# A change to a kernel

A Trainium2 kernel in raw Bass for eight cores. Each change is traced through the code before it is run; then its result is given, and at the end why.

## The inputs

From the reference program:

~~~python
kernel_name = 'mk_adaln_d1_jaxref_r8_7ec6e3'
~~~

The reference program's inputs, by name, type and shape, before any split over the cores:

~~~text
L0_attn_hidden_states: float32 [4, 1024, 256]
L0_attn_W_qkv: float32 [256, 8192]
L0_attn_W_z: float32 [256, 4096]
L0_attn_W_b: float32 [256, 32]
L0_attn_W_a: float32 [256, 32]
L0_attn_conv_w: float32 [8192, 4]
L0_attn_conv_b: float32 [8192]
L0_attn_dt_bias: float32 [32]
L0_attn_A_log: float32 [32]
L0_attn_norm_gamma: float32 [128]
L0_attn_W_out: float32 [4096, 256]
L0_ffn_w_gate_up: float32 [2048, 256]
L0_ffn_w_down: float32 [256, 1024]
L0_c: float32 [4, 256]
L0_wmod: float32 [256, 1536]
~~~

## The kernel

This version passes the check below. Parts that the changes do not touch are left out, as marked.

~~~python
from contextlib import ExitStack
from typing import NamedTuple
import numpy as np
import concourse.bass as bass
from concourse import mybir
F32 = mybir.dt.float32
BF16 = mybir.dt.bfloat16
ALU = mybir.AluOpType
ACT = mybir.ActivationFunctionType
CORES = 8
P = 128
BATCH, SEQ, D = 4, 1024, 256
KH, VH = 16, 32
C = 128
NC = 4
TOK = C * NC
HALVES = SEQ // TOK
NCC = HALVES * NC
KD = D // P
KEY_DIM = KH * P
# ... lines 21 to 23 left out
NI = INTER // P
NU = 2 * NC
BL = 32
NBL = C // BL
SB = 16
NSB = C // SB
SOLVE_OPS = 2 * (SB - 1)
# ... lines 31 to 36 stand in the diff
VEC = (0, 1, 3, 4)
ITEMS = HALVES * KH
POOL_SETUP = 14
WC = KD * 2 * P + 2 * D
class Item(NamedTuple):
    n: int
    @property
    def full(self):
        return self.n % HALVES == 1
    @property
    def f(self):
        return self.n // HALVES
    @property
    def k(self):
        return self.n // HALVES
    @property
    def p(self):
        return self.n % 2
    @property
    def w(self):
        return self.f % 2
    @property
    def r(self):
        return self.n % RING
    @property
    def l(self):
        return self.n % 3
    @property
    def m(self):
        return self.n // 2
    @property
    def half(self):
        return self.n % HALVES
    @property
    def first(self):
        return 0 if self.full else 1
    def before(self, of_prefix, of_full):
        return of_prefix * (self.n - self.f) + of_full * self.f
    def part(self, i):
        return self.before(3, 4) + i - self.first + 1
    def tap(self, i, j):
        return self.before(9, 12) + 3 * (i - self.first) + j
def adaln_block(nc, x, has_prefix, w_qkv, w_ba_in, w_c, conv_in, dt_bias, a_log, gamma, w_gu, w_down, cond, w_mod, out):
    ctx = ExitStack()
    def sb(name, shape, dt=F32):
        return ctx.enter_context(nc.sbuf_tensor(name, shape, dt))
    def sem(name):
        return ctx.enter_context(nc.semaphore(name))
    def need(eng, sem, value):
        if value > 0:
            eng.wait_ge(sem, value)
    with ctx:
        mask_incl = sb("mask_incl", [P, P])
        mask_after = sb("mask_after", [P, P])
        ident = sb("ident", [P, P])
# ... lines 92 to 97 left out
        conv_par = sb("conv_par", [P, KH, 4, 5])
        w_ba = sb("w_ba", [P, KD, 2 * VH])
        dt_b = sb("dt_b", [P, VH])
        neg_exp_a = sb("neg_exp_a", [P, VH])
# ... lines 102 to 107 left out
        ht = [sb(f"ht{t}", [P, KD, TOK]) for t in range(HALVES)]
        stats = sb("stats", [P, NCC + NC, 6])
        mean_var = sb("mean_var", [P, NCC + NC, 2])
        rstd = sb("rstd", [P, NCC + NC])
        table = sb("table", [P, 5, NCC, VH])
        states = sb("states", [P, KH, 2 * P])
        tails = sb("tails", [P, KH, 4, TAIL])
# ... lines 115 to 119 left out
        kt = [sb(f"kt{r}", [P, TOK]) for r in range(RING)]
        ktok = [sb(f"ktok{r}", [P, NC, P]) for r in range(RING)]
        pt = [sb(f"pt{r}", [P, NU, C]) for r in range(RING)]
        vs_all = sb("vs", [P, RING, NU, P])
        vs = [vs_all[:, r, :, :] for r in range(RING)]
        sca = [sb(f"sca{r}", [P, 8 * NC]) for r in range(RING)]
        lt = [sb(f"lt{l}", [P, NU, C]) for l in range(3)]
# ... lines 127 to 133 stand in the diff
        vt = sb("vt", [P, 2, TOK])
        ff_th = vt
        dec = sb("dec", [P, NU, C])
        kkm = sb("kkm", [P, NC, C])
        kqm = sb("kqm", [P, NC, C])
        ss = sb("ss", [P, 2 * NC])
        sums = sb("sums", [P, 2 * NC])
# ... lines 141 to 157 left out
        ssq = sb("ssq", [P, 2, 2])
        rr = sb("rr", [P, 2, 2])
        gt = sb("gt", [P, 2, P])
        got = sb("got", [P, 2, P])
        def flat(t):
            return t[:, :, :].rearrange("p a b -> p (a b)")
# ... lines 164 to 170 stand in the diff
        wgu_t = flat(cv_th).rearrange("p (k o) -> p k o", k=KD)
        wd_t = flat(raw)[:, 0:NI * D].rearrange("p (i d) -> p i d", i=NI)
        cond_rows = tmpq
        gate_sign = flat(lt[2])[:, 0:2 * D].rearrange("p (g d) -> p g d", g=2)
        au, th_b = (flat(lt[2])[:, 512 + i * NCC * VH:512 + (i + 1) * NCC * VH].rearrange("p (c h) -> p c h", c=NCC)
                    for i in range(2))
        a_abs, a_exp = (flat(kqm)[:, i * NCC * VH:(i + 1) * NCC * VH].rearrange("p (c h) -> p c h", c=NCC) for i in range(2))
# ... lines 178 to 183 stand in the diff
        X, Q, V, J = R = [ctx.enter_context(nc.psum_tensor(name, [P, 512], F32)) for name in ("x_", "q_", "v_", "j_")]
        names = """pool_setup in_small in_cond in_wmod in_x0 in_x1 in_x1_again in_ffn in_conv scratch_zero bank_zero
# ... lines 186 to 194 stand in the diff
        t16_ready q0_done q0_ready t32_done t32_ready
        mdiag t64_diag q1_done q1_ready m12_done t21_done m12_ready t21_ready q2_done q2_ready m2_done minv_ready
        s_masked ks_done qs_done r_ready tq_ready w_done ue_ready u_ready su_done pu_done s_upd o_ready
        z_done z_ready sg_ready og_ready sq_acc rr_eps rr_ready gt_ready gtr_done got_ready y_done"""
        S = {n: sem(n) for n in names.split()}
        wa_in, wc_in = [S["wa0"], S["wa1"]], [S["wc0"], S["wc1"]]
        def slots(slot):
            def item(n):
                return Item(n) if 0 <= n < ITEMS else None
            for t in range(ITEMS + 5):
                slot(*(item(t - stage) for stage in range(6)))
        def full(item):
            return item is not None and item.full
        def unit(h, c):
            return h * NC + c
        def scalar_of(a, which, c, h):
            return table[:, which, a.half * NC + c, 2 * a.k + h:2 * a.k + h + 1]
        block = ctx.enter_context(nc.Block())
        @block.sync
        def _(sp):
            sp.dma_start(xp, x[0]).then_inc(S["in_x0"], 16)
            sp.dma_start(cond_t[:, :], cond).then_inc(S["in_cond"], 16)
            sp.dma_start(w_mods, w_mod).then_inc(S["in_wmod"], 16)
            sp.dma_start(xt, x[1]).then_inc(S["in_x1"], 16)
            sp.dma_start(w_ba[:, :, :], w_ba_in).then_inc(S["in_small"], 16)
            with nc.allow_non_contiguous_dma(reason="small vectors, once"):
                sp.dma_start(gamma_c[:, :], gamma.rearrange("(p a) -> p a", a=1)).then_inc(S["in_small"], 16)
                sp.dma_start(prefix_flag[:, :], has_prefix).then_inc(S["in_small"], 16)
            sp.dma_start(dt_b[:, :], dt_bias.rearrange("(a h) -> a h", a=1).to_broadcast([P, VH])).then_inc(S["in_small"], 16)
            sp.dma_start(neg_exp_a[:, :], a_log.rearrange("(a h) -> a h", a=1).to_broadcast([P, VH])).then_inc(S["in_small"], 16)
            def load_wa(a):
                need(sp, S["proj_done"], (a.n - 1) * 4)
                sp.dma_start(wa[a.p][:, :, :], w_qkv[a.k]).then_inc(wa_in[a.p], 16)
            load_wa(Item(0))
            sp.dma_start(conv_par[:, :, :, :], conv_in).then_inc(S["in_conv"], 16)
            sp.wait_ge(S["pool_setup"], POOL_SETUP)
            sp.dma_start(t_scr, minv[0][0:NU * NBL, :, :].rearrange("p u i -> p (u i)")).then_inc(S["scratch_zero"], 16)
            sp.wait_ge(S["scratch_zero"], 16)
            def diagonal(b):
# ... lines 234 to 239 stand in the diff
                need(sp, S["lb_in"], n * 32)
                for b in range(NBL):
                    sp.dma_start(l_scr.rearrange("(u b) (j i) -> b j u i", b=NBL, i=BL)[b],
                                 lt[s.l][diagonal(b), :, diagonal(b)]).then_inc(S["lb_out"], 16)
                sp.wait_ge(S["lb_out"], (n + 1) * 16 * NBL)
                need(sp, S["solve_step"], (n - 1) * SOLVE_OPS)
                for half in range(2):
                    ps, hs = half_blocks(half)
                    sp.dma_start(blocks[s.p][ps, :].rearrange("u (j i) -> u j i", i=SB),
                                 l_scr.rearrange("u (j i) -> u j i", i=BL)[:, hs, hs]).then_inc(S["lb_in"], 16)
            def solved_back(v):
                n = v.n
                sp.wait_ge(S["solve_step"], (n + 1) * SOLVE_OPS)
                need(sp, S["t16_in"], n * 16)
                for half in range(2):
                    ps, hs = half_blocks(half)
                    sp.dma_start(t_scr.rearrange("u (c i) -> u c i", i=BL)[:, hs, hs],
                                 tinv[v.p][ps, :].rearrange("u (c i) -> u c i", i=SB)).then_inc(S["tb_out"], 16)
                sp.wait_ge(S["tb_out"], (n + 1) * 32)
                need(sp, S["t16_ready"], n)
                need(sp, S["t32_done"], n)
                sp.dma_start(t16t[:, :, :], t_scr.rearrange("(u b) (c i) -> (b c) u i", b=NBL, i=BL)).then_inc(S["t16_in"], 16)
            def load_wc(d):
                need(sp, S["y_done"], (d.f - 1) * NC)
                sp.dma_start(wc[d.w][:, :], w_c[d.k]).then_inc(wc_in[d.w], 16)
            def slot(a, s, v, d, c, o):
                if v is not None:
# ... lines 267 to 272 stand in the diff
                    blocks_out(a)
            slots(slot)
            sp.wait_ge(S["silu_done"], 7 * KH)
            sp.dma_start(wgu_t, w_gu).then_inc(S["in_ffn"], 16)
            sp.dma_start(wd_t, w_down).then_inc(S["in_ffn"], 16)
            sp.wait_ge(S["pu_done"], (KH - 1) * NC)
            sp.dma_start(xt, x[1]).then_inc(S["in_x1_again"], 16)
            sp.wait_ge(S["out_stored"], 16)
        @block.gpsimd
        def _(pool):
# ... lines 283 to 289 left out
            setup(pool.memset(ident[:, :], 0.0))
            setup(pool.memset(ones[:, :], 1.0), True)
            setup(pool.affine_select(out=ident[:, :], in_=ident[:, :], compare_op=ALU.not_equal, fill=1.0,
                                     base=0, pattern=[[-1, P]], channel_multiplier=1))
            for m in (mask_incl, mask_after):
                setup(pool.memset(m[:, :], 1.0))
            setup(pool.memset(eye_blocks[:, :], 0.0), True)
            setup(pool.affine_select(out=mask_incl[:, :], in_=mask_incl[:, :], compare_op=ALU.is_ge, fill=0.0,
                                     base=0, pattern=[[1, P]], channel_multiplier=-1))
            setup(pool.affine_select(out=mask_after[:, :], in_=mask_after[:, :], compare_op=ALU.is_gt, fill=0.0,
# ... lines 300 to 312 left out
            for t in range(HALVES):
                deviations(t, t * NC, (t + 1) * NC)
            pool.wait_ge(S["thb_ready"], 1)
            pool.tensor_scalar(table[:, BETA, :, :], th_b[:, :, :], 0.5, 0.5, ALU.mult, ALU.add).then_inc(S["beta_ready"], 1)
            pool.wait_ge(S["beta_ready"], 1)
            pool.wait_ge(S["g_ready"], 1)
            pool.wait_ge(S["exp_ready"], 2)
            pool.wait_ge(S["in_small"], 16 * 5)
            def head(a):
                pool.wait_ge(S["conv_tap"], a.before(9, 12))
                if a.full:
                    pool.wait_ge(S["tail_saved"], a.k + 1)
# ... lines 325 to 337 stand in the diff
                                   ALU.mult, ALU.mult).then_inc(S["tail_saved"], 1)
            def key_scalars(s):
                n, r = s.n, s.r
                base = n * 8
                pool.wait_ge(S["ssk_ready"], n * NC + NC)
                need(pool, S["ue_ready"], (n - 3) * NU)
# ... lines 344 to 358 left out
                cs = slice(s.half * NC, (s.half + 1) * NC)
                for h in range(2):
                    pool.tensor_tensor(sca[r][:, NAA + h * NC:NAA + (h + 1) * NC], rk2[:, 2 * NC:3 * NC],
                                       table[:, BETA, cs, 2 * s.k + h], ALU.mult).then_inc(S["sc_ready"], 1)
                pool.wait_ge(S["sc_ready"], n * 2 + 2)
                for h in range(2):
                    pool.tensor_tensor(sca[r][:, NAR + h * NC:NAR + (h + 1) * NC], sca[r][:, NAA + h * NC:NAA + (h + 1) * NC],
                                       table[:, EXP_REST, cs, 2 * s.k + h], ALU.mult).then_inc(S["scal_k"], 1)
            def query_scalars(s):
# ... lines 368 to 378 left out
                cs = slice(s.half * NC, (s.half + 1) * NC)
                for h in range(2):
                    pool.tensor_tensor(sca[r][:, EGQ + h * NC:EGQ + (h + 1) * NC], sca[r][:, RQ:RQ + NC],
                                       table[:, EXP_G, cs, 2 * s.k + h], ALU.mult).then_inc(S["scq_ready"], 1)
# ... lines 383 to 411 left out
            def slot(a, s, v, d, c, o):
                if full(o):
                    step(o, 3)
                if a is not None:
                    head(a)
                if full(c):
# ... lines 418 to 424 stand in the diff
                    mask_state(c)
                if a is not None and not a.full:
                    save_tail(a)
                if full(c):
                    step(c, 1)
                if a is not None:
# ... lines 431 to 438 left out
            deviations(HALVES, NCC, NCC + NC)
        @block.scalar
        def _(act):
# ... lines 442 to 444 left out
            act.activation(neg_exp_a[:, :], neg_exp_a[:, :], ACT.Exp).then_inc(S["a_decay"], 1)
            def modulate(t, dst, banks, v):
                act.wait_ge(S["mod_ready"], 3)
                for k in range(KD):
                    act.wait_ge(S["ht_psum"], t * KD + k + 1)
                    act.activation(dst[:, k, :], banks[k][:, :], ACT.Identity, bias=mod_t[:, v, k:k + 1],
                                   scale=mod_t[:, v + 1, k:k + 1]).then_inc(S["ht_ready"], 1)
            for t in range(HALVES):
                modulate(t, ht[t], R[2 * t:2 * t + 2], 0)
            ba = PB[0][:, :].rearrange("p (c h) -> p c h", c=NCC)
            act.wait_ge(S["ba_done"], 1)
            act.wait_ge(S["au_ready"], 1)
            act.activation(th_b[:, :, :], ba[:, :, 0:VH], ACT.Tanh, scale=0.5).then_inc(S["thb_ready"], 1)
            act.activation(a_abs, au[:, :, :], ACT.Abs).then_inc(S["abs_ready"], 1)
            act.wait_ge(S["abs_ready"], 1)
            act.activation(a_exp, a_abs, ACT.Exp, scale=-1.0).then_inc(S["aexp_ready"], 1)
# ... lines 461 to 463 left out
            act.wait_ge(S["cum_done"], 1)
            act.activation(table[:, EXP_G:EXP_ALL, :, :].rearrange("p e c h -> p (e c h)"), PB[1][:, :], ACT.Exp
                           ).then_inc(S["exp_ready"], 1)
            act.activation(table[:, EXP_ALL, :, :].rearrange("p c h -> p (c h)"), R[2][:, 0:NCC * VH], ACT.Exp
                           ).then_inc(S["exp_ready"], 1)
            act.wait_ge(S["in_conv"], 16)
            def evacuate(a, i):
                act.wait_ge(S["proj_done"], a.n * 4 + i + 1)
                if a.n > 0:
                    front = Item(a.n - 1)
                    act.wait_ge(S["silu_done"], front.part(max(i, front.first)))
                    if i == 0:
                        act.wait_ge(S["tail_saved"], a.n - a.f)
                if i < a.first:
                    act.activation(raw[:, i, TOK:TOK + TAIL], PB[i % 2][:, 0:TAIL], ACT.Copy).then_inc(S["raw_in"], 1)
                    return
# ... lines 480 to 491 stand in the diff
                act.wait_ge(S["conv_tap"], a.tap(i, 3))
                act.activation(th[:, i, :], cv[:, i, :], ACT.Tanh, scale=0.5).then_inc(S["th_ready"], 1)
            def k_rows(s):
                n = s.n
                act.wait_ge(S["kt_done"], n + 1)
                need(act, S["su_done"], (n - 3) * NC)
                act.activation(ktok[s.r][:, :, :], PB[1][:, :].rearrange("p (c i) -> p c i", c=NC), ACT.Copy
# ... lines 499 to 505 left out
            def k_products(s):
                act.wait_ge(S["kk_done"], s.n + 1)
                need(act, S["lt_ready"], s.n * NU)
                act.activation(kkm[:, :, :], PB[0][:, :].rearrange("p (c i) -> p c i", c=NC), ACT.Copy
                               ).then_inc(S["kkm_ready"], 1)
            def q_sums(s):
                act.wait_ge(S["qt_done"], s.f + 1)
                need(act, S["scal_q"], s.f * 3)
                for c in range(NC):
                    act.activation(squares[:, :, :], PB[0][:, c * P:(c + 1) * P].rearrange("p (a b) -> p a b", a=NC), ACT.Square,
                                   accum_out=sums[:, c:c + 1]).then_inc(S["ssq_ready"], 1)
                    act.wait_ge(S["ssq_ready"], s.f * NC + c + 1)
            def v_rows(s, h):
# ... lines 519 to 522 left out
                for c in range(NC):
                    act.activation(vs[r][:, unit(h, c), :], PB[h][:, c * P:(c + 1) * P], ACT.Copy,
                                   scale=sca[r][:, NK + c:NK + c + 1]).then_inc(S["vs_ready"], 1)
            def blocks_of(bank, rows=slice(0, P)):
                return bank[rows, 0:NU * BL].rearrange("p (u i) -> p u i", u=NU)
            def joined32(d):
                act.wait_ge(S["t32_done"], d.n + 1)
                need(act, S["q1_done"], d.n)
                act.activation(t32[:, :, :], blocks_of(J), ACT.Copy).then_inc(S["t32_ready"], 1)
# ... lines 532 to 537 left out
            def coupling32(d):
                act.wait_ge(S["q1_done"], d.n + 1)
                need(act, S["t21_done"], d.n)
                act.activation(q1s[:, :, :], blocks_of(J), ACT.Copy).then_inc(S["q1_ready"], 1)
            def joined64(d):
                act.wait_ge(S["m12_done"], d.n + 1)
                for b in range(2):
                    lo, mid = 64 * b, 64 * b + BL
                    act.activation(minv[d.p][lo:mid, :, mid:mid + BL], blocks_of(J, slice(lo, mid)), ACT.Copy
                                   ).then_inc(S["m12_ready"], 1)
            def lower64(d):
                act.wait_ge(S["t21_done"], d.n + 1)
                act.activation(t64[BL:64, :, 0:BL], blocks_of(J, slice(BL, 64)), ACT.Copy).then_inc(S["t21_ready"], 1)
            def couplings64(d):
                act.wait_ge(S["q2_done"], d.n + 1)
                act.activation(q2s[64:P, :, :], J[64:P, :].rearrange("p (u i) -> p u i", u=NU), ACT.Copy
                               ).then_inc(S["q2_ready"], 1)
            def joined128(d):
                act.wait_ge(S["m2_done"], d.n + 1)
                act.activation(minv[d.p][0:64, :, 64:P], J[0:64, :].rearrange("p (u i) -> p u i", u=NU), ACT.Copy
# ... lines 558 to 571 left out
            def new_values(c, j):
# ... lines 573 to 576 left out
                for h in range(2):
                    e = NAR + h * NC + j
                    act.activation(us_end[:, h, :], X[:, (2 + h) * P:(3 + h) * P], ACT.Copy, scale=sca[c.r][:, e:e + 1]
                                   ).then_inc(S["ue_ready"], 1)
                if c.full:
                    need(act, S["pu_done"], c.f * NC + j)
                    for h in range(2):
                        e = NAA + h * NC + j
                        act.activation(us[:, h, :], X[:, (2 + h) * P:(3 + h) * P], ACT.Copy, scale=sca[c.r][:, e:e + 1]
# ... lines 586 to 598 left out
            def slot(a, s, v, d, c, o):
# ... lines 600 to 619 left out
                if c is not None:
                    new_values(c, 3)
                if full(c):
                    decayed_q(c, 3)
                if a is not None:
                    tanh(a, 1)
                if d is not None:
# ... lines 627 to 638 stand in the diff
                    flush(o, 3)
                if full(c):
                    flush(c, 0)
                    square_sums(c, 2)
                if a is not None:
                    k_products(a)
                if d is not None:
# ... lines 646 to 673 left out
            modulate(HALVES, ht[1], R[0:2], 2)
            for i in range(NI):
                bank = PB[0] if i % 2 == 0 else R[2]
# ... lines 677 to 682 left out
        def _(dve):
            def layernorm(src, dst, t):
# ... lines 685 to 691 left out
                for c in range(NC):
                    e = t * NC + c
                    dve.tensor_scalar(dst[:, c, :], src[:, c, :], mean_var[:, e, 0:1], rstd[:, e:e + 1], ALU.subtract, ALU.mult
# ... lines 695 to 706 left out
            for t, (name, src) in enumerate((("in_x0", xp), ("in_x1", xt))):
                dve.wait_ge(S[name], 16)
                layernorm(src, hn[t], t)
# ... lines 710 to 717 left out
            ba = PB[0][:, :].rearrange("p (c h) -> p c h", c=NCC)
            dve.wait_ge(S["ba_done"], 1)
            dve.tensor_tensor(au[:, :, :], ba[:, :, VH:2 * VH], dt_b[:, :].unsqueeze(1).to_broadcast([P, NCC, VH]), ALU.add
                              ).then_inc(S["au_ready"], 1)
            dve.wait_ge(S["aln_ready"], 1)
            dve.wait_ge(S["au_ready"], 1)
            dve.scalar_tensor_tensor(out=au[:, :, :], in0=au[:, :, :], scalar=0.0, in1=a_ln,
                                     op0=ALU.max, op1=ALU.add).then_inc(S["g_mul"], 1)
            dve.wait_ge(S["g_mul"], 1)
# ... lines 727 to 732 stand in the diff
            dve.wait_ge(S["gate_step"], 1)
            dve.tensor_scalar(gate_sign[:, :, :], gate_sign[:, :, :], -1.0, None, ALU.add).then_inc(S["gate_step"], 1)
            dve.wait_ge(S["gate_step"], 2)
            dve.tensor_tensor(gate_b[:, :, :], rows, gate_sign[:, :, :], ALU.mult).then_inc(S["gate_step"], 1)
            dve.wait_ge(S["gate_step"], 3)
            dve.scalar_tensor_tensor(out=gate_b[:, :, :], in0=gate_b[:, :, :], scalar=GATE_MIN, in1=gate_sign[:, :, :],
                                     op0=ALU.max, op1=ALU.mult).then_inc(S["gate_step"], 1)
            dve.tensor_reduce(out=ident_bl[:, :], in_=ident[:, :].rearrange("p (b c) -> p c b", c=BL), op=ALU.add,
                              axis=mybir.AxisListType.X).then_inc(S["eye_ready"], 1)
            dve.wait_ge(S["eye_ready"], 1)
            dve.tensor_copy(q0s[:, :, :], ident_bl[:, :].unsqueeze(1).to_broadcast([P, NU, BL])).then_inc(S["eye_ready"], 1)
            dve.tensor_reduce(out=second_half[:, :], in_=ident_bl[:, SB:BL], op=ALU.add, axis=mybir.AxisListType.X
# ... lines 745 to 748 left out
            def taps(a, lo, hi):
                for step in range(max(lo, 3 * a.first), hi):
                    i, j = step // TAIL, step % TAIL + 1
                    if j == 1:
                        dve.wait_ge(S["raw_in"], a.n * 4 + i + 1)
                        dve.wait_ge(S["conv_start"], a.part(i))
                        dve.wait_ge(S["head_ready"], a.n + 1)
                    else:
                        dve.wait_ge(S["conv_tap"], a.tap(i, j - 1))
                    dve.scalar_tensor_tensor(out=cv[:, i, :], in0=raw[:, i, TAIL - j:TAIL - j + TOK],
                                             scalar=conv_par[:, a.k, i, j:j + 1], in1=cv[:, i, :], op0=ALU.mult, op1=ALU.add
                                             ).then_inc(S["conv_tap"], 1)
            def silu(s, i):
# ... lines 762 to 771 left out
                dve.wait_ge(S["th_ready"], s.part(i))
                dve.scalar_tensor_tensor(out=dst, in0=th[:, i, :], scalar=1.0, in1=cv[:, i, :],
                                         op0=ALU.add, op1=ALU.mult).then_inc(S["silu_done"], 1)
            def mask_kq(s):
                dve.wait_ge(S["kq_done"], s.f + 1)
                dve.tensor_tensor(kqm[:, :, :], PB[1][:, :].rearrange("p (c i) -> p c i", c=NC),
                                  mask_incl[:, :].unsqueeze(1).to_broadcast([P, NC, C]), ALU.mult).then_inc(S["kqm_ready"], 1)
            def systems(s, h):
# ... lines 780 to 786 stand in the diff
                    u, e = unit(h, c), NAA + h * NC + c
                    dve.scalar_tensor_tensor(out=lt[s.l][:, u, :], in0=kkm[:, c, :], scalar=sca[s.r][:, e:e + 1],
                                             in1=dec[:, u, :], op0=ALU.mult, op1=ALU.mult).then_inc(S["lt_ready"], 1)
            def products(s, h):
                dve.wait_ge(S["kqm_ready"], s.f + 1)
                need(dve, S["pu_done"], (s.f - 1) * NC)
                us_ = slice(h * NC, (h + 1) * NC)
                dve.tensor_tensor(pt[s.r][:, us_, :], kqm[:, :, :], dec[:, us_, :], ALU.mult).then_inc(S["pt_ready"], 1)
            def solve(v, lo, hi):
# ... lines 796 to 802 left out
                for e in range(lo, hi):
                    j = e // 2
                    rows, cols = SB - 1 - j, j + 1
                    need(dve, S["solve_step"], base + e)
                    prod = solve_tmp[:, 0:rows * cols].rearrange("p (c i) -> p c i", i=rows)
                    if e % 2 == 0:
                        coef = block[:, j * SB + j + 1:(j + 1) * SB].unsqueeze(1).to_broadcast([NU * NSB, cols, rows])
                        row = inv[:, 0:cols, j:j + 1].to_broadcast([NU * NSB, cols, rows])
                        dve.tensor_tensor(prod, coef, row, ALU.mult).then_inc(S["solve_step"], 1)
                    else:
                        rest = inv[:, 0:cols, j + 1:SB]
# ... lines 814 to 819 left out
            def couplings16(d):
                dve.wait_ge(S["q0_done"], d.n + 1)
                dve.scalar_tensor_tensor(out=q0s[:, :, 0:SB], in0=J[:, 0:NU * SB].rearrange("p (u i) -> p u i", u=NU),
                                         scalar=second_half[:, 0:1],
                                         in1=ident_bl[:, 0:SB].unsqueeze(1).to_broadcast([P, NU, SB]), op0=ALU.mult, op1=ALU.add
                                         ).then_inc(S["q0_ready"], 1)
            def turned32(d):
                dve.wait_ge(S["t32_ready"], d.n + 1)
                need(dve, S["w_done"], (d.n - 1) * NC)
                for b in range(NBL):
                    blk = slice(b * BL, (b + 1) * BL)
                    dve.transpose(minv[d.p][blk, :, blk], J[blk, 0:NU * BL].rearrange("p (u i) -> p u i", u=NU)
                                  ).then_inc(S["mdiag"], 1)
            def right_side(c, j, h):
# ... lines 834 to 837 left out
                dve.scalar_tensor_tensor(out=rn[:, h, :], in0=X[:, h * P:(h + 1) * P],
                                         scalar=scalar_of(c, EXP_G, j, h), in1=vs[c.r][:, unit(h, j), :],
                                         op0=ALU.mult, op1=ALU.subtract).then_inc(S["r_ready"], 1)
            def state(c, j):
                dve.wait_ge(S["su_done"], c.n * NC + j + 1)
                for h in range(2):
                    st = states[:, c.k, h * P:(h + 1) * P]
                    dve.scalar_tensor_tensor(out=st, in0=st, scalar=scalar_of(c, EXP_ALL, j, h),
                                             in1=X[:, h * P:(h + 1) * P], op0=ALU.mult, op1=ALU.add
# ... lines 847 to 970 left out
            def gated_add(dst, src, banks, gate, half_sem, done_sem):
                for i in range(2):
                    dve.tensor_tensor(y_tmp[:, 2 * i:2 * i + 2, :], banks[i][:, :].rearrange("p (c d) -> p c d", c=2),
                                      gate_b[:, gate, :].unsqueeze(1).to_broadcast([P, 2, D]), ALU.mult).then_inc(half_sem, 1)
# ... lines 975 to 977 left out
            dve.wait_ge(S["y_done"], KH * NC)
# ... lines 979 to 982 left out
            layernorm(x1, hn[0], HALVES)
            for i in range(NI):
                gate, up = (PB[0], PB[1]) if i % 2 == 0 else (R[2], R[3])
# ... lines 986 to 996 left out
        def _(pe):
            mm = pe.matmul
            def to_channels(t, src, banks):
                pe.wait_ge(S["hn_ready"], t * NC + NC)
                for k in range(KD):
                    for c in range(NC):
                        last = pe.transpose(banks[k][:, c * P:(c + 1) * P], src[:, c, k * P:(k + 1) * P], ident[:, :])
                    last.then_inc(S["ht_psum"], 1)
# ... lines 1005 to 1007 left out
            for i, v in enumerate(VEC):
                for hh in range(KD):
                    o = i * KD + hh
                    for k in range(KD):
                        last = mm(Y[0][:, o:o + 1], w_mods[:, k, v * D + hh * P:v * D + (hh + 1) * P], cond_silu[:, k:k + 1],
                                  start=(k == 0), stop=(k == KD - 1))
            last.then_inc(S["mod_done"], 1)
            to_channels(0, hn[0], R[0:2])
            pe.wait_ge(S["rows_ready"], KD)
            for i, v in enumerate((2, 5)):
                for k in range(KD):
                    last = mm(Y[1][:, i * D:(i + 1) * D], cond_rows[:, k, :], w_mods[:, k, v * D:(v + 1) * D],
                              start=(k == 0), stop=(k == KD - 1))
            last.then_inc(S["gates_done"], 1)
            to_channels(1, hn[1], R[2:4])
            pe.wait_ge(S["in_small"], 16 * 5)
            for t in range(HALVES):
                pe.wait_ge(S["ht_ready"], (t + 1) * KD)
                for c in range(NC):
                    o = (t * NC + c) * 2 * VH
                    for k in range(KD):
                        last = mm(PB[0][:, o:o + 2 * VH], ht[t][:, k, c * C:(c + 1) * C], w_ba[:, k, :],
                                  start=(k == 0), stop=(k == KD - 1))
            last.then_inc(S["ba_done"], 1)
            pe.wait_ge(S["g_ready"], 1)
            g_all = table[:, G_, :, :].rearrange("p c h -> p (c h)")
            for i, (m, o) in enumerate(((mask_incl, PB[1][:, 0:NCC * VH]), (mask_after, PB[1][:, NCC * VH:2 * NCC * VH]),
# ... lines 1035 to 1040 stand in the diff
            for y in Y:
                for g in range(2):
                    last = mm(y[:, g * D:(g + 1) * D], zeros[:, 0:P], zeros, start=True, stop=True, skip_group_check=True)
# ... lines 1044 to 1049 stand in the diff
                    if i == 0:
                        pe.wait_ge(wa_in[a.p], (a.m + 1) * 16)
                    if i < 2:
                        need(pe, S["vs_ready"], a.n * NU)
                    elif i - 2 < a.first:
                        pe.wait_ge(S["raw_in"], a.n * 4 + i - 1)
                    else:
                        pe.wait_ge(S["conv_start"], a.part(i - 2))
                last = mm(PB[i % 2][:, 0:tokens.stop - tokens.start], wa[a.p][:, k, i * P:(i + 1) * P], ht[a.half][:, k, tokens],
# ... lines 1059 to 1072 stand in the diff
                last.then_inc(S["kt_done"], 1)
# ... lines 1074 to 1080 stand in the diff
                    pe.wait_ge(S["silu_done"], s.part(1))
                for c in range(NC):
                    cs = slice(c * C, (c + 1) * C)
                    last = mm(PB[i][:, cs], kt[s.r][:, cs], rhs[:, cs], start=True, stop=True)
                last.then_inc(done, 1)
            def q_rows(s):
                pe.wait_ge(S["kkm_ready"], s.n + 1)
                pe.wait_ge(S["silu_done"], s.part(1))
                for c in range(NC):
                    last = pe.transpose(PB[0][:, c * P:(c + 1) * P], qt[s.r][:, c * C:(c + 1) * C], ident[:, :])
                last.then_inc(S["qt_done"], 1)
            def v_rows(s, h):
# ... lines 1093 to 1102 left out
                pe.wait_ge(S["silu_done"], s.part(2 + h))
                for c in range(NC):
                    last = pe.transpose(PB[h][:, c * P:(c + 1) * P], vt[:, h, c * C:(c + 1) * C], ident[:, :])
                last.then_inc(S["v_tr"], 1)
            def z_rows(c, i):
# ... lines 1108 to 1114 left out
                for j in (2 * i, 2 * i + 1):
                    for k in range(KD):
                        last = mm(V[:, j % 2 * 2 * P:(j % 2 + 1) * 2 * P], ht[1][:, k, j * C:(j + 1) * C], wz[c.w][:, k, :],
                                  start=(k == 0), stop=(k == KD - 1))
                last.then_inc(S["z_done"], 1)
            def to_value_channels(c, j):
# ... lines 1121 to 1125 left out
                for h in range(2):
                    last = pe.transpose(V[:, h * P:(h + 1) * P], gt[:, h, :], ident[:, :])
                last.then_inc(S["gtr_done"], 1)
            def project_out(c, j):
                pe.wait_ge(S["got_ready"], c.f * NC + j + 1)
                for h in range(2):
                    last = mm(Y[j // 2][:, j % 2 * D:(j % 2 + 1) * D], got[:, h, :], wo[c.w][:, h, :], start=False, stop=False,
                              skip_group_check=True)
                last.then_inc(S["y_done"], 1)
            def join16(d):
# ... lines 1136 to 1139 left out
                for u in range(NU):
                    for b in range(NBL):
                        blk = slice(b * BL, (b + 1) * BL)
                        last = mm(J[blk, u * SB:(u + 1) * SB], lt[d.l][blk, u, blk], t16[blk, u, 0:SB],
                                  start=True, stop=True)
                last.then_inc(S["q0_done"], 1)
            def make32(d):
# ... lines 1147 to 1149 left out
                for u in range(NU):
                    for b in range(NBL):
                        blk = slice(b * BL, (b + 1) * BL)
                        last = mm(J[blk, u * BL:(u + 1) * BL], t16t[blk, u, :], q0s[blk, u, :], start=True, stop=True)
                last.then_inc(S["t32_done"], 1)
            def join32(d):
                n = d.n
                pe.wait_ge(S["mdiag"], n * NBL + NBL)
                for u in range(NU):
                    for b in range(2):
                        lo, mid, hi = 64 * b, 64 * b + BL, 64 * b + 64
                        last = mm(J[mid:hi, u * BL:(u + 1) * BL], lt[d.l][lo:mid, u, mid:hi], t32[lo:mid, u, :],
                                  start=True, stop=True)
                last.then_inc(S["q1_done"], 1)
            def make64(d):
                n, minv_d = d.n, minv[d.p]
                pe.wait_ge(S["q1_ready"], n + 1)
                for u in range(NU):
                    for b in range(2):
                        lo, mid, hi = 64 * b, 64 * b + BL, 64 * b + 64
                        last = mm(J[lo:mid, u * BL:(u + 1) * BL], q1s[mid:hi, u, :], minv_d[mid:hi, u, mid:hi],
                                  start=True, stop=True)
                last.then_inc(S["m12_done"], 1)
                for u in range(NU):
                    last = mm(J[BL:64, u * BL:(u + 1) * BL], minv_d[BL:64, u, BL:64], q1s[BL:64, u, :], start=True, stop=True)
                last.then_inc(S["t21_done"], 1)
            def join64(d):
# ... lines 1177 to 1180 left out
                for u in range(NU):
                    last = mm(J[64:P, u * 64:(u + 1) * 64], lt[d.l][0:64, u, 64:P], t64[:, u, :], start=True, stop=True)
                last.then_inc(S["q2_done"], 1)
            def make128(d):
                n = d.n
                pe.wait_ge(S["q2_ready"], n + 1)
                for u in range(NU):
                    last = mm(J[0:64, u * 64:(u + 1) * 64], q2s[64:P, u, :], minv[d.p][64:P, u, 64:P], start=True, stop=True)
                last.then_inc(S["m2_done"], 1)
            def states_in(c, j):
                n = c.n
                cs = slice(j * C, (j + 1) * C)
# ... lines 1193 to 1197 left out
                mm(X[:, 0:2 * P], kt[c.r][:, cs], states[:, c.k, :], start=True, stop=True).then_inc(S["ks_done"], 1)
                if c.full:
                    need(pe, S["o_ready"], c.f * NC + j)
                    mm(Q[:, 0:2 * P], qt[c.r][:, cs], states[:, c.k, :], start=True, stop=True).then_inc(S["qs_done"], 1)
            def w_rows(c, j):
                n = c.n
                pe.wait_ge(S["r_ready"], n * NU + 2 * j + 2)
                for h in range(2):
                    last = mm(X[:, (2 + h) * P:(3 + h) * P], minv[c.p][:, unit(h, j), :], rn[:, h, :], start=True, stop=True)
                last.then_inc(S["w_done"], 1)
            def chunk_out(c, j):
# ... lines 1209 to 1212 left out
                mm(X[:, 0:2 * P], ktok[c.r][:, j, :], us_end[:, :, :].rearrange("p h i -> p (h i)"), start=True, stop=True
                   ).then_inc(S["su_done"], 1)
                if c.full:
                    pe.wait_ge(S["pt_ready"], c.f * 2 + 2)
                    pe.wait_ge(S["tq_ready"], c.f * NU + 2 * j + 2)
                    for h in range(2):
                        last = mm(Q[:, (2 + h) * P:(3 + h) * P], pt[c.r][:, unit(h, j), :], us[:, h, :], start=True, stop=True)
# ... lines 1220 to 1224 left out
            def slot(a, s, v, d, c, o):
# ... lines 1226 to 1244 left out
                    to_value_channels(o, 3)
                if c is not None:
                    w_rows(c, 3)
                if a is not None:
                    parts(a, 3)
                if d is not None:
# ... lines 1251 to 1264 stand in the diff
                    states_in(d, 0)
                if a is not None:
                    gram(a, 0)
                    k_rows(a)
                if d is not None:
                    w_rows(d, 0)
# ... lines 1271 to 1305 left out
            to_channels(HALVES, hn[0], R[0:2])
            pe.wait_ge(S["ht_ready"], (HALVES + 1) * KD)
            pe.wait_ge(S["in_ffn"], 32)
            for i in range(NI):
                pair = (PB[0], PB[1]) if i % 2 == 0 else (R[2], R[3])
                need(pe, S["ff_ready"], i - 1)
                for bank, o, done in ((pair[0], i, S["gate_done"]), (pair[1], NI + i, S["up_done"])):
                    for k in range(KD):
                        last = mm(bank[:, :], wgu_t[:, k, o * P:(o + 1) * P], ht[1][:, k, :], start=(k == 0), stop=(k == KD - 1))
                    last.then_inc(done, 1)
            pe.wait_ge(S["ff_ready"], NI)
            for c in range(NC):
                for i in range(NI):
                    last = mm(R[c // 2][:, c % 2 * D:(c % 2 + 1) * D], ff[:, i, c * C:(c + 1) * C], wd_t[:, i, :],
# ... lines 1320 to 1322 left out
def build_program():
    nc = bass.Bass("TRN2", target_bir_lowering=False)
    def given(name, shape):
        return nc.dram_tensor(name, shape, F32, kind="ExternalInput").ap()
    adaln_block(
        nc,
        x=given("x", [HALVES, P, NC, D]),
        has_prefix=given("has_prefix", [P, 1]),
        w_qkv=given("w_qkv", [KH, P, KD, 4 * P]),
        w_ba_in=given("w_ba_in", [P, KD, 2 * VH]),
        w_c=given("w_c", [KH, P, WC]),
        conv_in=given("conv_in", [P, KH, 4, 5]),
        dt_bias=given("dt_bias", [VH]),
        a_log=given("a_log", [VH]),
# ... lines 1337 to 1341 left out
        out=nc.dram_tensor("out", [P, NC, D], F32, kind="ExternalOutput").ap(),
    )
    return nc
def by_head(parts, axis):
# ... lines 1346 to 1348 left out
    q, k = (t.reshape(*shape, KH, 1, P, *rest) for t in (q, k))
    v = v.reshape(*shape, KH, 2, P, *rest)
    return np.concatenate((q, k, v), axis=axis + 1)
def kernel(L0_attn_hidden_states, L0_attn_W_qkv, L0_attn_W_z, L0_attn_W_b, L0_attn_W_a, L0_attn_conv_w,
# ... lines 1353 to 1357 left out
    w_qkv = qkv.reshape(KD, P, KH, 4 * P).transpose(2, 1, 0, 3)
    w_z = np.asarray(L0_attn_W_z).reshape(KD, P, KH, 2 * P).transpose(2, 1, 0, 3).reshape(KH, P, KD * 2 * P)
    w_o = np.asarray(L0_attn_W_out).reshape(KH, 2, P, D).transpose(0, 2, 1, 3).reshape(KH, P, 2 * D)
# ... lines 1361 to 1363 left out
    shared = {
        "w_qkv": w_qkv,
        "w_ba_in": w_ba.reshape(KD, P, 2 * VH).transpose(1, 0, 2),
# ... lines 1367 to 1377 left out
    for core in range(CORES):
        b, half = divmod(core, HALVES)
        halves = x[b].reshape(HALVES, NC, P, D).transpose(0, 2, 1, 3)
        prefix = halves[0] if half else np.zeros_like(halves[0])
        in_maps.append({
            **shared,
            "x": np.ascontiguousarray(np.stack((prefix, halves[half]))),
            "has_prefix": np.full((P, 1), half, np.float32),
# ... lines 1386 to 1389 left out
    for core in range(CORES):
        b, half = divmod(core, HALVES)
        out[b, half * TOK:(half + 1) * TOK] = res.results[core]["out"].transpose(1, 0, 2).reshape(TOK, D)
    return out
~~~

## The check

Each version is built for the chip and then run in the instruction-level simulator with its race detector on. The run must end, and the outputs must be finite and agree with the reference within bounds. A version can fail by a data race, a semaphore race, a deadlock, NaN or inf, wrong values, a read of memory that it has not written, or a refusal by the build. The simulator fills memory that was never written with NaN and refuses most reads of bytes that still belong to an earlier tile.

## Change 1, to the kernel above

~~~diff
--- before.py
+++ after.py
@@ -31,6 +31,7 @@
 EPS_NORM = 1e-6
 EPS_LN = 1e-5
 GATE_MIN = 0.25
+LOG_MIN = -1e30
 BETA, G_, EXP_G, EXP_REST, EXP_ALL = range(5)
 RQ, NK, NAA, EGQ, NAR = 0, NC, 2 * NC, 4 * NC, 6 * NC
 RING = 4
@@ -127,7 +128,8 @@
         blocks = [sb(f"blocks{p}", [NU * NSB, SB * SB]) for p in range(2)]
         tinv = [sb(f"tinv{p}", [NU * NSB, SB * SB]) for p in range(2)]
         minv = [sb(f"minv{p}", [P, NU, C]) for p in range(2)]
-        gm = sb("gm", [P, NU, C])
+        gm = [sb(f"gm{p}", [P, NU, C]) for p in range(2)]
+        g_rows = sb("g_rows", [P, HALVES, C])
         raw = sb("raw", [P, 4, TAIL + TOK])
         cv_th = sb("cv_th", [P, 8, TOK])
         cv, th = cv_th[:, 0:4, :], cv_th[:, 4:8, :]
@@ -164,7 +166,7 @@
         xp, xt = (flat(b).rearrange("p (c d) -> p c d", c=NC) for b in pt[0:2])
         ff_g = flat(pt[2]).rearrange("p (a t) -> p a t", a=2)
         w_mods = vs_all[:, 0:3, :, :].rearrange("p r u i -> p (r u i)").rearrange("p (k n) -> p k n", k=KD)
-        hn = [flat(b).rearrange("p (c d) -> p c d", c=NC) for b in (gm, lt[1])]
+        hn = [flat(b).rearrange("p (c d) -> p c d", c=NC) for b in (gm[0], lt[1])]
         x1 = flat(dec).rearrange("p (c d) -> p c d", c=NC)
         y_tmp = flat(pt[3]).rearrange("p (c d) -> p c d", c=NC)
         ff = vs_all[:, :, :, :].rearrange("p r u i -> p (r u i)").rearrange("p (i t) -> p i t", i=NI)
@@ -178,6 +180,7 @@
         a_ln = flat(kkm)[:, 0:NCC * VH].rearrange("p (c h) -> p c h", c=NCC)
         zeros = flat(us_end)
         l_scr = nc.dram_tensor("l_scratch", [NU * NBL, BL * BL], F32, kind="Internal").ap()
+        g_scr = nc.dram_tensor("g_scratch", [HALVES * KH, NU * C], F32, kind="Internal").ap()
         t_scr = nc.dram_tensor("t_scratch", [NU * NBL, BL * BL], F32, kind="Internal").ap()
         Y = [ctx.enter_context(nc.psum_tensor(f"y{i}", [P, 512], F32)) for i in range(2)]
         PB = [ctx.enter_context(nc.psum_tensor(f"pb{i}", [P, 512], F32)) for i in range(2)]
@@ -186,9 +189,10 @@
         cond_tanh a_decay neg_a silu_half cond_ready rows_ready mod_done gates_done mod_ready gate_step eye_ready y_zero
         ln_stats ln_eps ln_rstd hn_ready ht_psum ht_ready ba_done au_ready thb_ready abs_ready aexp_ready
         aln_ready g_ready g_mul cum_done exp_ready beta_ready
+        cum_rows rows_copied cum_cols cum_ready rows_out rows_in gm_sub
         x1_half x1_ready gate_done up_done th_ff ff_half ff_ready down_done down_half out_ready out_stored
         wa0 wa1 wc0 wc1
-        head_ready gm_ready proj_done raw_in conv_start conv_tap tail_saved d_done d_ready
+        head_ready gm_ready proj_done raw_in conv_start conv_tap tail_saved d_ready
         th_ready silu_done kk_done kq_done kkm_ready kqm_ready qt_done ssq_ready ssk_ready
         scal_k scal_q sc_ready scq_ready kt_done ktok_ready v_tr vs_ready lt_ready pt_ready
         lb_out lb_in tb_init solve_step tb_out t16_in
@@ -234,6 +238,19 @@
                 return slice(b * BL, (b + 1) * BL)
             def half_blocks(half):
                 return slice(half * NU * NBL, (half + 1) * NU * NBL), slice(half * SB, (half + 1) * SB)
+            for t in range(HALVES):
+                sp.wait_ge(S["rows_copied"], 1)
+                for c in range(NC):
+                    sp.dma_start(g_scr[t * KH:(t + 1) * KH, :].rearrange("k (h c i) -> c (k h) i", h=2, c=NC)[c],
+                                 g_rows[c * VH:(c + 1) * VH, t, :]).then_inc(S["rows_out"], 16)
+            sp.wait_ge(S["rows_out"], HALVES * NC * 16)
+            sp.wait_ge(S["ht_psum"], HALVES * KD)
+            def load_rows(a):
+                need(sp, S["d_ready"], a.n - 1)
+                row = a.half * KH + a.k
+                sp.dma_start(gm[a.p][:, :, :].rearrange("p u i -> p (u i)"),
+                             g_scr[row:row + 1, :].to_broadcast([P, NU * C])).then_inc(S["rows_in"], 16)
+            load_rows(Item(0))
             def blocks_out(s):
                 n = s.n
                 sp.wait_ge(S["lt_ready"], n * NU + NU)
@@ -267,6 +284,7 @@
                     solved_back(v)
                 if a is not None and a.n + 1 < ITEMS:
                     load_wa(Item(a.n + 1))
+                    load_rows(Item(a.n + 1))
                 if full(s):
                     load_wc(s)
                 if a is not None:
@@ -325,13 +343,16 @@
                     pool.tensor_copy(raw[:, :, 0:TAIL], tails[:, a.k, :, :]).then_inc(S["head_ready"], 1)
                 else:
                     pool.memset(raw[:, :, 0:TAIL], 0.0).then_inc(S["head_ready"], 1)
-            def masked_g(a):
-                need(pool, S["ht_psum"], 2 * KD)
-                need(pool, S["d_done"], a.n * 2)
-                for h in range(2):
-                    for c in range(NC):
-                        pool.tensor_scalar(gm[:, unit(h, c), :], mask_incl[:, :], scalar_of(a, G_, c, h), 1.0,
-                                           ALU.mult, ALU.mult).then_inc(S["gm_ready"], 1)
+            def log_decays(a):
+                rows = gm[a.p][:, :, :].rearrange("p (h c) i -> p h c i", h=2)
+                cols = table[:, G_, a.half * NC:(a.half + 1) * NC, 2 * a.k:2 * a.k + 2].rearrange("p c h -> p h c")
+                pool.wait_ge(S["rows_in"], a.n * 16 + 16)
+                pool.wait_ge(S["cum_ready"], 1)
+                pool.tensor_tensor(rows, rows, cols.unsqueeze(3).to_broadcast([P, 2, NC, C]), ALU.subtract
+                                   ).then_inc(S["gm_sub"], 1)
+                pool.wait_ge(S["gm_sub"], a.n + 1)
+                pool.tensor_scalar(gm[a.p][:, :, :], gm[a.p][:, :, :], 0.0, LOG_MIN, ALU.min, ALU.max
+                                   ).then_inc(S["gm_ready"], 1)
             def save_tail(a):
                 pool.wait_ge(S["raw_in"], a.n * 4 + 4)
                 pool.tensor_scalar(tails[:, a.k, :, :], raw[:, :, TOK:TOK + TAIL], prefix_flag[:, 0:1], 1.0,
@@ -418,7 +439,7 @@
                     step(c, 0)
                     gates(c, 1)
                 if a is not None:
-                    masked_g(a)
+                    log_decays(a)
                 if s is not None:
                     start_solver(s)
                 if c is not None and not c.full:
@@ -480,12 +501,11 @@
                 act.activation(raw[:, i, TAIL:TAIL + TOK], PB[i % 2][:, :], ACT.Copy).then_inc(S["raw_in"], 1)
                 act.activation(cv[:, i, :], PB[i % 2][:, :], ACT.Identity, bias=conv_par[:, a.k, i, 4:5],
                                scale=conv_par[:, a.k, i, 0:1]).then_inc(S["conv_start"], 1)
-            def decay(a, h):
-                act.wait_ge(S["d_done"], a.n * 2 + h + 1)
+            def decay(a):
+                act.wait_ge(S["gm_ready"], a.n + 1)
                 need(act, S["lt_ready"], a.n * NU)
                 need(act, S["pt_ready"], a.f * 2)
-                act.activation(dec[:, h * NC:(h + 1) * NC, :], PB[h][:, :].rearrange("p (c i) -> p c i", c=NC), ACT.Exp
-                               ).then_inc(S["d_ready"], 1)
+                act.activation(dec[:, :, :], gm[a.p][:, :, :], ACT.Exp).then_inc(S["d_ready"], 1)
             def tanh(a, i):
                 if i < a.first:
                     return
@@ -627,12 +647,11 @@
                     couplings64(d)
                 if a is not None:
                     evacuate(a, 3)
-                    decay(a, 0)
                 if d is not None:
                     joined128(d)
                 if a is not None:
                     tanh(a, 2)
-                    decay(a, 1)
+                    decay(a)
                 if full(d):
                     decayed_q(d, 0)
                 if full(o):
@@ -727,6 +746,11 @@
             dve.wait_ge(S["neg_a"], 1)
             dve.tensor_tensor(table[:, G_, :, :], au[:, :, :], neg_exp_a[:, :].unsqueeze(1).to_broadcast([P, NCC, VH]),
                               ALU.mult).then_inc(S["g_ready"], 1)
+            dve.wait_ge(S["cum_rows"], 1)
+            dve.tensor_copy(g_rows[:, :, :].rearrange("p t i -> p (t i)"), X[:, 0:HALVES * C]).then_inc(S["rows_copied"], 1)
+            dve.wait_ge(S["cum_done"], 1)
+            dve.wait_ge(S["cum_cols"], 1)
+            dve.tensor_copy(table[:, G_, :, :].rearrange("p c h -> p (c h)"), J[:, 0:NCC * VH]).then_inc(S["cum_ready"], 1)
             dve.wait_ge(S["gates_done"], 1)
             rows = Y[1][:, :].rearrange("p (g d) -> p g d", g=2)
             dve.tensor_scalar(gate_sign[:, :, :], rows, 0.0, 2.0, ALU.is_ge, ALU.mult).then_inc(S["gate_step"], 1)
@@ -780,7 +804,7 @@
                 n = s.n
                 if h == 0:
                     need(dve, S["q2_done"], n - 2)
-                    dve.wait_ge(S["d_ready"], n * 2 + 2)
+                    dve.wait_ge(S["d_ready"], n + 1)
                     dve.wait_ge(S["sc_ready"], n * 2 + 2)
                     dve.wait_ge(S["kkm_ready"], n + 1)
                 for c in range(NC):
@@ -1035,6 +1059,14 @@
                                         (ones, R[2][:, 0:NCC * VH]))):
                 last = mm(o, m[:, :], g_all, start=True, stop=True)
             last.then_inc(S["cum_done"], 1)
+            for t in range(HALVES):
+                last = mm(X[:, t * C:(t + 1) * C], table[:, G_, t * NC:(t + 1) * NC, :].rearrange("p c h -> p (c h)"),
+                          mask_incl[:, :], start=True, stop=True)
+            last.then_inc(S["cum_rows"], 1)
+            pe.wait_ge(S["rows_copied"], 1)
+            for t in range(HALVES):
+                last = pe.transpose(J[:, t * P:(t + 1) * P], g_rows[:, t, :], ident[:, :])
+            last.then_inc(S["cum_cols"], 1)
             pe.wait_ge(S["gate_step"], 3)
             pe.wait_ge(S["mod_ready"], 1)
             pe.wait_ge(S["bank_zero"], 1)
@@ -1044,6 +1076,7 @@
             last.then_inc(S["y_zero"], 1)
             pe.wait_ge(S["thb_ready"], 1)
             pe.wait_ge(S["exp_ready"], 2)
+            pe.wait_ge(S["cum_ready"], 1)
             def project(a, i, k):
                 tokens = slice(0, TOK) if i >= a.first else slice(TOK - TAIL, TOK)
                 if k == 0:
@@ -1059,14 +1092,9 @@
                           start=(k == 0), stop=(k == KD - 1))
                 if k == KD - 1:
                     last.then_inc(S["proj_done"], 1)
-            def decay(a, h):
-                pe.wait_ge(S["gm_ready"], a.n * NU + NU)
-                pe.wait_ge(S["conv_start"], a.part(2 + h))
-                mm(PB[h][:, :], mask_after[:, :], gm[:, h * NC:(h + 1) * NC, :].rearrange("p c i -> p (c i)"),
-                   start=True, stop=True).then_inc(S["d_done"], 1)
             def k_rows(s):
                 n = s.n
-                pe.wait_ge(S["d_ready"], n * 2 + 2)
+                pe.wait_ge(S["conv_start"], s.part(3))
                 pe.wait_ge(S["silu_done"], s.part(1) if not s.full else s.part(0))
                 for c in range(NC):
                     last = pe.transpose(PB[1][:, c * P:(c + 1) * P], kt[s.r][:, c * C:(c + 1) * C], ident[:, :])
@@ -1074,7 +1102,7 @@
             def gram(s, i):
                 rhs, done = ((kt[s.r], S["kk_done"]), (qt[s.r], S["kq_done"]))[i]
                 if i == 0:
-                    pe.wait_ge(S["d_ready"], s.n * 2 + 1)
+                    pe.wait_ge(S["conv_start"], s.part(2))
                     pe.wait_ge(S["silu_done"], s.part(1) if not s.full else s.part(0))
                 else:
                     pe.wait_ge(S["ktok_ready"], s.n + 1)
@@ -1251,14 +1279,10 @@
                     join64(d)
                 if c is not None:
                     chunk_out(c, 3)
-                if a is not None:
-                    decay(a, 0)
                 if d is not None:
                     make128(d)
                 if full(o):
                     project_out(o, 2)
-                if a is not None:
-                    decay(a, 1)
                 if full(c):
                     to_value_channels(c, 0)
                 if d is not None:
~~~

### Trace

1. The hunks in order.
- `LOG_MIN` is added.
- `gm` becomes two buffers, and `g_rows` [128, 2, 128] is new.
- `hn[0]` now aliases `gm[0]`.
- DRAM `g_scr` [32, 1024] is new.
- Semaphores: seven are added (`cum_rows` to `gm_sub`), `d_done` goes.
- SP: eight stores to `g_scr`, then `load_rows` for item 0, and for item n+1 in slot n.
- Pool: `masked_g` becomes `log_decays`.
- ACT: `decay` is one Exp from SBUF `gm[a.p]`, and the slot calls it once.
- DVE: copies X to `g_rows` and J to `table[:, G_]`; `systems` waits for `d_ready` n+1.
- PE: cumulative sums into X, transposes into J, a wait on `cum_ready`; `decay` is gone, and `k_rows` and `gram` wait on `conv_start`.

2. Arithmetic. The old product summed g over k with p < k ≤ i, and gave 0 for i < p. The new value is cum_i − cum_p, clipped above at 0. The sums are of decays with a negative sign, so for i < p the difference is non-negative and clips to 0. For i ≥ p it equals the old sum. `cum_cols` transposes the same `g_rows` values that are stored to DRAM, so the diagonal cancels. `LOG_MIN` touches only extreme values, and Exp of those is 0. The value agrees up to rounding.

3. Layout. `mm(X[:, t * C:(t + 1) * C], table[:, G_, t * NC:(t + 1) * NC, :]...)` has 4·32 = 128 stationary columns, so output row c·32 + head holds cum over i. The transpose for t lands in J columns t·128 + c·32 + head, which is (t·NC + c)·VH + head, the layout of `table[:, G_]`. The store takes `g_rows[c * VH:(c + 1) * VH, t, :]`, 32 partitions. On the DRAM side k steps 1024 and h steps 512 with size 2, so (k h) merges into one dimension of 32, and head 2k+h matches. Row `a.half * KH + a.k` is read back as (h c i), which is the unit order h·NC + c. Closed.

4. Setup banks. Is X or J still being read when PE overwrites it? X and J last held `to_channels` output. PE waited for `ht_ready` up to 4 before the `ba` matmuls, so ACT has read them. DVE reads X after `cum_rows`, and PE goes to J only after `rows_copied`. DVE reads J after `cum_cols`, and PE passes `cum_ready` before `project`. The Y zeroing between uses other banks. `table[:, G_]` is overwritten only after `cum_done` and `cum_cols`, hence after the matmuls that read it. Does DVE block PE? PE needs only `g_ready` and `rows_copied` on this path, both supplied before DVE reaches the gate steps. No cycle.

5. `g_scr`. SP waits `rows_out` for HALVES·NC·16 = 2·4·16 = 128. That is the total of all eight stores, so the partial counts do not matter, and the bytes are written before the first load. `ht_psum` ≥ 4 means that both halves have been transposed out of `hn[0]`, so `gm[0]` is free.

6. Steady state of the `gm` buffers. `load_rows` of n needs `d_ready` ≥ n−1, meaning items 0 to n−2 have had their Exp. Item n−2 is the last user of `gm[n % 2]`, and ACT waited for its `gm_ready`, so Pool is done too. For n=2 the need is 1, and for n=31 it is 30. The overwrite is protected. At the end, `layernorm(x1, hn[0], HALVES)` writes `gm[0]` after DVE has waited `d_ready` 32 in `systems`. Closed.

7. Completion of the loads. `load_rows` ends in `.then_inc(S["rows_in"], 16)` for every item, whichever buffer it fills. Pool waits `pool.wait_ge(S["rows_in"], a.n * 16 + 16)`. Can a later load be in flight when that wait is tested?
- First trip: `load_rows(Item(0))` is issued in setup. The next SP work is slot 0, where v and s are absent. `load_wa(Item(1))` has `proj_done` need (1−1)·4 = 0, so no wait. `load_rows(Item(1))` has need 0, so no wait. Loads 0 and 1 are both in flight, and neither was waited for by SP.
- Pool for item 0 waits for 16. The Trainium skill's DMA page says that a DMA's engines each post part of the 16 when their share lands, and that two DMAs in flight on one semaphore can fill each other's count. It also says that sharing a queue does not order completions. Eight counts from load 0 and eight from load 1 make 16 while half of `gm[0]` is stale.

8. Does some other wait order them in a middle trip? Load 11 is issued in slot 10 with need `d_ready` ≥ 10, so item 9's decay is done. That proves load 9 landed, not load 10. Load 10 was issued in slot 9, before `blocks_out(9)`, whose `lt_ready` wait concerns item 9. Nothing on SP waits `rows_in`. `load_wa(Item(11))` waits `proj_done` 40, which also says nothing of load 10. So none of these waits shows that load 10 has landed. By contrast, `wa_in` is one semaphore per parity: two loads of the same parity are separated by the `proj_done` need, and that projection first waited for the earlier load. `rows_in` has no such split.

9. Remaining places. Pool's subtraction writes SBUF in place with at most three free dimensions, no PSUM operand, and `gm_sub` orders the second instruction. `gm_sub` and `gm_ready` count one per item, and `d_ready` one per item; `systems` waits n+1. `dec` keeps its `lt_ready` and `pt_ready` guards. `gram` on PB[0] waits `conv_start` `part(2)` and `k_rows` on PB[1] waits `part(3)`, the last evacuations of those banks. For item 0, first = 1, `part(2)` = 2 and `part(3)` = 3, matching three evacuations counted. Lines using `d_done` among those left out are not visible.

10. Deadlock. In slot n SP needs `d_ready` ≥ n, and `blocks_out(n−1)` already required item n−1's `lt_ready`, which follows its decay. No cycle.

11. Weighing. Values, layout, banks and progress close. The fault is `rows_in`: the wait for 16 can be met by increments of load 0 or load 1, because nothing orders load 1's issue after load 0's completion. It is present from the first trip on every schedule, as an unordered pair. The stale read of `gm[0]` is its consequence, so the forecast is a semaphore race reported on `rows_in`.

Verdict before the run: it fails with a semaphore race (chance of passing: 10 in 100).

### Result

The version failed with a semaphore race.

~~~text
SemaphoreRace: Pool (I-840) waits for semaphore $145 rows_in >= 16, which can be met by SP (I-72) (incremented it to 16) and also by SP (I-74) (incremented it to 32): on hardware the wait may pass after either.
~~~

## Trying a fix

Steps 7 and 8 found it: Pool's I-840 is item 0's `rows_in` >= 16, and SP's I-72 and I-74 are `load_rows` for items 0 and 1, raising the count to 16 and 32. Each `gm` buffer needs its own semaphore, as `wa_in` has; an SP wait would serialize the loads.

~~~diff
--- before.py
+++ after.py
@@ -190,5 +190,5 @@
         ln_stats ln_eps ln_rstd hn_ready ht_psum ht_ready ba_done au_ready thb_ready abs_ready aexp_ready
         aln_ready g_ready g_mul cum_done exp_ready beta_ready
-        cum_rows rows_copied cum_cols cum_ready rows_out rows_in gm_sub
+        cum_rows rows_copied cum_cols cum_ready rows_out rows0 rows1 gm_sub
         x1_half x1_ready gate_done up_done th_ff ff_half ff_ready down_done down_half out_ready out_stored
         wa0 wa1 wc0 wc1
@@ -203,4 +203,5 @@
         S = {n: sem(n) for n in names.split()}
         wa_in, wc_in = [S["wa0"], S["wa1"]], [S["wc0"], S["wc1"]]
+        rows_in = [S["rows0"], S["rows1"]]
         def slots(slot):
             def item(n):
@@ -250,5 +251,5 @@
                 row = a.half * KH + a.k
                 sp.dma_start(gm[a.p][:, :, :].rearrange("p u i -> p (u i)"),
-                             g_scr[row:row + 1, :].to_broadcast([P, NU * C])).then_inc(S["rows_in"], 16)
+                             g_scr[row:row + 1, :].to_broadcast([P, NU * C])).then_inc(rows_in[a.p], 16)
             load_rows(Item(0))
             def blocks_out(s):
@@ -347,5 +348,5 @@
                 rows = gm[a.p][:, :, :].rearrange("p (h c) i -> p h c i", h=2)
                 cols = table[:, G_, a.half * NC:(a.half + 1) * NC, 2 * a.k:2 * a.k + 2].rearrange("p c h -> p h c")
-                pool.wait_ge(S["rows_in"], a.n * 16 + 16)
+                pool.wait_ge(rows_in[a.p], (a.m + 1) * 16)
                 pool.wait_ge(S["cum_ready"], 1)
                 pool.tensor_tensor(rows, rows, cols.unsqueeze(3).to_broadcast([P, 2, NC, C]), ALU.subtract
~~~

Item n waits for (n // 2 + 1) * 16 on its parity's semaphore. The next load there, n+2, needs `d_ready` >= n+1, so item n's Exp is done, which waited for `gm_ready` and hence for Pool's wait. Both sequences reach 256 after sixteen loads. One more semaphore is used. The remaining risk is a second fault behind this one, such as an ordering that the removed `d_ready` waits on PE supplied to left-out lines. Chance of passing: 83 in 100.

The patched version passed the check.

The run confirms that the race on `rows_in` is gone and that no second fault shows in the simulator; the patched version was not run on a chip. The patch cures the fault: each parity's count belongs to one load until Pool's wait for it has passed. It adds no wait, so loads into the two buffers may still overlap, and it keeps the whole change at the cost of one semaphore.

## Why change 1 failed

A wait for a count of DMA increments is sound only if an increment it did not count is ordered after the wait, or after the increments it counted. Both the message and the Trainium skill's DMA page support this: a later DMA's early completions can fill an earlier one's count. On a chip Pool could therefore subtract from stale parts of `gm[0]` (not run), so a chip could be harmed too.

Before the change no DMA filled `gm`: Pool's `masked_g` computed it from `mask_incl`, after `need(pool, S["d_done"], a.n * 2)`, so there was no load to count.

The trace in hindsight. Step 7 decided it. In the patched version it does, since each parity's wait counts whole loads only.

Step 5 is wrong that both halves were transposed out of `hn[0]`: `to_channels(1, hn[1], R[2:4])` reads the second half from `hn[1]`, which is `lt[1]`. Its conclusion that `gm[0]` is free stands, because the wait for 4 covers the first half's transposes.

The passing run of the patched version supports the closures on layout, banks and progress in the simulator only.

To carry over. When a change prefetches by DMA into alternating buffers, check that the next load's increments on a shared semaphore are ordered after the wait for the first load, or after the first load's own increments. Where neither holds, use one semaphore per in-flight slot, as the Trainium skill's DMA page says.
